# A change to a kernel

A Trainium2 kernel in raw Bass. Each change is traced through the code before it is run; then its result is given, and at the end why.

## The inputs

From the reference program:

~~~python
kernel_name = 'mk_adj_preln_d4_adj_r2_c3cbf2'
~~~

The reference program's inputs, by name, type and shape:

~~~text
x: float32 [64, 128, 256]
adj: float32 [128, 128]
L0_gnn_Wq: float32 [256, 256]
L0_gnn_Wk: float32 [256, 256]
L0_gnn_Wv: float32 [256, 256]
L1_gnn_W: float32 [256, 256]
L1_gnn_a: float32 [512, 1]
L1_gnn_beta: float32 [1]
L2_gnn_weight: float32 [256, 256]
L2_gnn_bias: float32 [256]
L3_gnn_Wq: float32 [256, 256]
L3_gnn_bq: float32 [256]
L3_gnn_Wk: float32 [256, 256]
L3_gnn_bk: float32 [256]
L3_gnn_Wv: float32 [256, 256]
L3_gnn_bv: float32 [256]
L3_gnn_Wo: float32 [256, 256]
L3_gnn_bo: float32 [256]
~~~

## The kernel

This version passes the check below. Parts that the changes do not touch are left out, as marked.

~~~python
from contextlib import ExitStack
import numpy as np
import concourse.bass as bass
from concourse import mybir
F32 = mybir.dt.float32
F32R = mybir.dt.float32r
ALU = mybir.AluOpType
ACT = mybir.ActivationFunctionType
AX_X = mybir.AxisListType.X
def gnn_stack_kernel(nc, x, adj, w):
    GRAPHS, N, D = x.shape
    PAIRS = GRAPHS // 2
    C = D // 128
    HEADS = 8
    HD = D // HEADS
    R = 128 // HD
    EPS = 1e-5
    ALPHA = 0.2
    QSCALE = float(HD) ** -0.5
    out = w["out"]
    assert N == 128 and C == 2 and HD == 32 and GRAPHS % 2 == 0
    with ExitStack() as ctx:
        def sb(name, shape, dt=F32):
            return ctx.enter_context(nc.sbuf_tensor(name, shape, dt))
        def sem(name):
            return ctx.enter_context(nc.semaphore(name))
        bank = [ctx.enter_context(nc.psum_tensor(f"bank{i}", [128, 512], F32)) for i in range(8)]
        xs = sb("xs", [128, GRAPHS, D])
        ident = sb("ident", [128, 128])
        ones = sb("ones", [128, 128])
        adj_sb = sb("adj_sb", [128, N])
        m_qk = [sb(f"m_qk{k}", [128, C, D], F32R) for k in range(2)]
        wv0T = [sb(f"wv0T{k}", [128, C, D], F32R) for k in range(2)]
        w1 = sb("w1", [128, C, D + 2])
        beta = sb("beta", [128, 1])
        nadjT = sb("nadjT", [128, N])
        w2 = [sb(f"w2_{k}", [128, C, D], F32R) for k in range(2)]
        rows = sb("rows", [128, 3, D])
        mbias = sb("mbias", [128, N])
        wq3 = [sb(f"wq3_{k}", [128, C, D], F32R) for k in range(2)]
# ... lines 41 to 52 left out
        xn = sb("xn", [128, 2, D])
        xn2 = sb("xn2", [128, 2, D])
        hT = sb("hT", [128, C, 2, N])
        hTs = [sb(f"hTs{k}", [128, C, 2, N], F32R) for k in range(2)]
        yTs = [[sb(f"yTs{b}{k}", [128, C, 2, N], F32R) for k in range(2)] for b in range(2)]
        tT = sb("tT", [128, C, 2, N])
        val = sb("val", [128, 2, D + 2])
        val1 = sb("val1", [128, 2, D + 2])
        relm = sb("relm", [128, 2, N])
        relsq = sb("relsq", [128, 2, N])
        norm2 = sb("norm2", [128, 2])
        rnorm = sb("rnorm", [128, 2])
        wide = [sb(f"wide{g}", [128, HEADS, N]) for g in range(2)]
        prob = [sb(f"prob{g}", [128, HEADS, N]) for g in range(2)]
# ... lines 67 to 71 left out
        adj_pair = adj_sb[:, :].unsqueeze(1).to_broadcast([128, 2, N])
        mbias_pair = mbias[:, :].unsqueeze(1).to_broadcast([128, 2, N])
        def x_of(p, g):
            return xs[:, bass.ds(2 * p + g, 1), :].rearrange("p a d -> p (a d)")
        def x_pair(p):
            return xs[:, bass.ds(2 * p, 2), :]
        def since(n):
            return max(n, 0) if isinstance(n, int) else n
        def layer_norm_stats(dve, p, dve_step, stats_ready, b=0):
            for g in range(2):
                ins = nc.vector.bn_stats(stats[:, b, g, :], x_of(p, g))
            ins.then_inc(dve_step, 1)
            dve.wait_ge(dve_step, 1)
            dve.wait_ge(dve_step, 2 * p + 1)
            for g in range(2):
                ins = nc.vector.bn_aggr(mv[:, b, g, :], stats[:, b, g, :])
            ins.then_inc(dve_step, 1)
            dve.wait_ge(dve_step, 2 * p + 2)
            nc.vector.tensor_scalar(nmean[:, b, :], mv[:, b, :, 0], -1.0, None, ALU.mult)
            nc.vector.tensor_scalar(vare[:, b, :], mv[:, b, :, 1], EPS, None, ALU.add).then_inc(stats_ready, 1)
        def inverse_root(pool, p, stats_ready, rstd_ready, b=0):
            pool.wait_ge(stats_ready, p + 1)
            nc.gpsimd.tensor_tensor(rstd[:, b, :], vare[:, b, :], mhalf[:, :], ALU.pow).then_inc(rstd_ready, 1)
        def root_and_shift(pool, p, stats_ready, rstd_ready, shift_ready, b=0):
            inverse_root(pool, p, stats_ready, rstd_ready, b)
            pool.wait_ge(rstd_ready, p + 1)
            nc.gpsimd.tensor_tensor(shift[:, b, :], nmean[:, b, :], rstd[:, b, :], ALU.mult).then_inc(shift_ready, 1)
        wld = sem("c_weights_loaded")
        c_id0, c_id1, c_ident, c_ones = sem("c_id0"), sem("c_id1"), sem("c_ident"), sem("c_ones")
# ... lines 101 to 103 left out
        with ExitStack() as cctx:
            wq0 = cctx.enter_context(nc.sbuf_tensor("wq0", [128, C, D], F32))
            wk0 = cctx.enter_context(nc.sbuf_tensor("wk0", [128, C, D], F32))
            wv0 = cctx.enter_context(nc.sbuf_tensor("wv0", [128, C, D], F32))
            w1T = cctx.enter_context(nc.sbuf_tensor("w1T", [128, C, D], F32))
            a12 = cctx.enter_context(nc.sbuf_tensor("a12", [128, 2, C], F32))
            row1 = cctx.enter_context(nc.sbuf_tensor("row1", [1, 3 * D + 2], F32))
            deg = cctx.enter_context(nc.sbuf_tensor("deg", [128, 6], F32))
            adjn = cctx.enter_context(nc.sbuf_tensor("adjn", [128, N], F32))
            raw = [cctx.enter_context(nc.sbuf_tensor(f"raw{k}", [128, C, D], F32)) for k in range(5)]
            with nc.Block() as block:
                @block.sync
                def _(sp):
                    w1_cols = w1[:, :, 0:D]
                    for dst, src in ((wq0, w["L0_gnn_Wq"]), (wk0, w["L0_gnn_Wk"]), (wv0, w["L0_gnn_Wv"]),
                                     (w1_cols, w["L1_gnn_W"]), (raw[0], w["L2_gnn_weight"]),
                                     (raw[1], w["L3_gnn_Wq"]), (raw[2], w["L3_gnn_Wk"]), (raw[3], w["L3_gnn_Wv"]),
                                     (raw[4], w["L3_gnn_Wo"])):
                        sp.dma_start(dst if dst is w1_cols else dst[:, :, :], src.rearrange("(c p) n -> p c n", p=128)).then_inc(wld, 16)
                    sp.dma_start(adj_sb[:, :], adj).then_inc(wld, 16)
                    with nc.allow_non_contiguous_dma("columns of small vectors"):
                        sp.dma_start(a12[:, :, :].rearrange("p k c -> p (k c)"), w["L1_gnn_a"].rearrange("(k p) o -> p (k o)", p=128)).then_inc(wld, 16)
                        sp.dma_start(bq[:, :], w["L3_gnn_bq"].rearrange("(c p) -> p c", p=128)).then_inc(wld, 16)
                        sp.dma_start(bk[:, :], w["L3_gnn_bk"].rearrange("(c p) -> p c", p=128)).then_inc(wld, 16)
                    for k, name in enumerate(("L2_gnn_bias", "L3_gnn_bv", "L3_gnn_bo")):
                        sp.dma_start(row1[0:1, k * D:(k + 1) * D], w[name].rearrange("(o n) -> o n", o=1)).then_inc(wld, 16)
                    sp.dma_start(row1[0:1, 3 * D:3 * D + 1], w["L1_gnn_beta"].rearrange("(o n) -> o n", o=1)).then_inc(wld, 16)
                LOADED = 16 * 17
# ... lines 132 to 135 left out
                def _(pool):
                    nc.gpsimd.memset(ones[:, :], 1.0).then_inc(c_ones, 1)
                    nc.gpsimd.memset(mhalf[:, :], -0.5).then_inc(c_mhalf, 1)
                    nc.gpsimd.memset(ident[:, :], 0.0).then_inc(c_id0, 1)
                    pool.wait_ge(c_id0, 1)
                    nc.gpsimd.affine_select(out=ident[:, :], in_=ident[:, :], compare_op=ALU.not_equal, fill=1.0,
                                            base=0, pattern=[[-1, 128]], channel_multiplier=1).then_inc(c_ident, 1)
                    pool.wait_ge(c_mhalf, 1)
                    pool.wait_ge(c_step, 2)
                    nc.gpsimd.tensor_tensor(deg[:, 4:5], deg[:, 2:3], mhalf[:, 0:1], ALU.pow).then_inc(c_root, 1)
                @block.tensor
                def _(pe):
                    pe.wait_ge(wld, LOADED)
                    pe.wait_ge(c_ones, 1)
                    for d in range(C):
                        for e in range(C):
# ... lines 152 to 172 left out
                    ins.then_inc(c_pe, 1)
                    pe.wait_ge(c_dve, 2)
                    nc.tensor.transpose(bank[6][:, 0:N], adjn[:, :], ident[:, :]).then_inc(c_pe, 1)
                @block.vector
                def _(dve):
                    dve.wait_ge(wld, LOADED)
                    dve.wait_ge(c_pe, 3)
                    nc.vector.tensor_copy(w1T[:, :, :], bank[4][:, :].rearrange("p (c n) -> p c n", c=C)).then_inc(c_dve, 1)
                    nc.vector.tensor_copy(rows[:, 0:2, :], bank[1][:, :].rearrange("p (c n) -> p c n", c=2))
                    nc.vector.tensor_copy(rows[:, 2, :], bank[2][:, 0:D])
                    nc.vector.tensor_copy(beta[:, :], bank[2][:, D:D + 1])
                    nc.vector.tensor_scalar(mbias[:, :], adj_sb[:, :], -1.0, 1e9, ALU.add, ALU.mult)
                    nc.vector.tensor_scalar(bq[:, :], bq[:, :], QSCALE, None, ALU.mult)
                    nc.vector.tensor_reduce(deg[:, 0:1], adj_sb[:, :], AX_X, ALU.add).then_inc(c_step, 1)
                    dve.wait_ge(c_step, 1)
                    nc.vector.tensor_scalar(deg[:, 1:2], deg[:, 0:1], 0.0, None, ALU.is_gt)
                    nc.vector.tensor_scalar(deg[:, 2:3], deg[:, 0:1], float(np.finfo(np.float32).tiny), None,
                                            ALU.max).then_inc(c_step, 1)
                    dve.wait_ge(c_root, 1)
                    nc.vector.tensor_tensor(deg[:, 3:4], deg[:, 1:2], deg[:, 4:5], ALU.mult).then_inc(c_step, 1)
                    dve.wait_ge(c_step, 3)
                    nc.vector.tensor_scalar(adjn[:, :], adj_sb[:, :], deg[:, 3:4], None, ALU.mult).then_inc(c_dve, 1)
                    dve.wait_ge(c_pe, 5)
                    nc.vector.tensor_copy(w1[:, :, D:D + 2], bank[5][:, 0:2 * C].rearrange("p (c k) -> p c k", c=C))
                    nc.vector.tensor_scalar(nadjT[:, :], bank[6][:, 0:N], deg[:, 3:4], None, ALU.mult).then_inc(c_dve, 1)
                    for k, (parts, src) in enumerate(splits):
                        dve.wait_ge(c_high, k + 1)
                        nc.vector.tensor_tensor(parts[1][:, :, :], src, parts[0][:, :, :].bitcast(F32), ALU.subtract)
                    dve.wait_ge(c_dve, 3)
                @block.scalar
                def _(act):
                    act.wait_ge(wld, LOADED)
                    act.wait_ge(c_pe, 3)
                    for parts, src in splits:
                        nc.scalar.copy(parts[0][:, :, :], src).then_inc(c_high, 1)
        def transposes(pe_ps):
            for c in range(C):
# ... lines 210 to 212 left out
            return ins
        def node_product(ps_g, weight, g):
            for c in range(C):
                ins = nc.tensor.matmul(ps_g, hT[:, c, g, :], weight[:, c, :], start=(c == 0), stop=(c == C - 1))
            return ins
        PARTS = ((0, 0), (0, 1), (1, 0))
# ... lines 219 to 235 left out
        xn_ready, tr_done, hT_ready = sem("l0_xn_ready"), sem("l0_tr_done"), sem("l0_hT_ready")
# ... lines 237 to 240 left out
        stats_ready, rstd_ready = sem("l0_stats_ready"), sem("l0_rstd_ready")
        out_done, x_done, dstep = sem("l0_out_done"), sem("l0_x_done"), sem("l0_dve_step")
        HT, TT, VV, RR, NO, OO = bank[0:6]
        with nc.Block() as block:
            @block.sync
            def _(sp):
                sp.dma_start(xs[:, 0:2, :], x[0:2, :, :].rearrange("g n d -> n g d")).then_inc(x_loaded, 16)
                with sp.Fori(1, PAIRS) as p:
                    sp.wait_ge(x_loaded, 16 * p)
                    sp.dma_start(x_pair(p), x[bass.ds(2 * p, 2), :, :].rearrange("g n d -> n g d")).then_inc(x_loaded, 16)
            @block.tensor
            def _(pe):
                def turn(p):
                    pe.wait_ge(xn_ready, p + 1)
                    pe.wait_ge(hT_ready, since(p))
                    transposes(HT).then_inc(tr_done, 1)
# ... lines 257 to 287 left out
                def step(p):
                    t_product(p)
                    turn(p + 1)
                    values(p)
                    relation(p)
                    outputs(p - 1)
# ... lines 294 to 302 left out
            def _(act):
                def relu_high(p):
                    act.wait_ge(tr_done, p + 1)
                    act.wait_ge(v_done, since(p))
                    nc.scalar.activation(hT_high, HT[:, :], ACT.Relu).then_inc(high_ready, 1)
                def relu_T(p):
                    act.wait_ge(low_ready, p + 1)
                    act.wait_ge(rel_done, since(p))
                    nc.scalar.activation(hT_flat, HT[:, :], ACT.Relu).then_inc(hT_ready, 1)
                def copy_t(p):
                    act.wait_ge(t_done, p + 1)
                    nc.scalar.copy(tT[:, :, :, :].rearrange("p c g n -> p (c g n)"), TT[:, :]).then_inc(tT_ready, 1)
                def copy_v(p):
                    act.wait_ge(v_done, p + 1)
                    act.wait_ge(out_done, since(p))
                    nc.scalar.copy(val[:, :, 0:D], VV[:, :].rearrange("p (g n) -> p g n", g=2)).then_inc(v_ready, 1)
                relu_high(0)
                relu_T(0)
                copy_t(0)
                relu_high(1)
                copy_v(0)
                relu_T(1)
                with act.Fori(1, PAIRS - 1) as p:
                    copy_t(p)
                    relu_high(p + 1)
                    copy_v(p)
                    relu_T(p + 1)
                copy_t(PAIRS - 1)
                copy_v(PAIRS - 1)
            @block.gpsimd
            def _(pool):
                def squares(p):
                    pool.wait_ge(relm_ready, p + 1)
                    nc.gpsimd.tensor_tensor(relsq[:, :, :], relm[:, :, :], relm[:, :, :], ALU.mult).then_inc(relsq_ready, 1)
                def inverse_norm(p):
                    pool.wait_ge(n2_ready, p + 1)
                    nc.gpsimd.tensor_tensor(rnorm[:, :], norm2[:, :], mhalf[:, :], ALU.pow).then_inc(rn_ready, 1)
                for p in range(3):
                    inverse_root(pool, p, stats_ready, rstd_ready)
                squares(0)
                with pool.Fori(1, PAIRS - 2) as p:
                    inverse_root(pool, p + 2, stats_ready, rstd_ready)
                    squares(p)
                    inverse_norm(p - 1)
                for p in range(PAIRS - 2, PAIRS):
                    squares(p)
                    inverse_norm(p - 1)
                inverse_norm(PAIRS - 1)
            @block.vector
            def _(dve):
                def statistics(p):
                    dve.wait_ge(x_loaded, 16 * p + 16)
                    layer_norm_stats(dve, p, dstep, stats_ready)
                def normalise(p):
                    dve.wait_ge(rstd_ready, p + 1)
                    dve.wait_ge(tr_done, since(p))
                    for g in range(2):
                        ins = nc.vector.tensor_scalar(xn[:, g, :], x_of(p, g), mv[:, 0, g, 0:1], rstd[:, 0, g:g + 1],
                                                      ALU.subtract, ALU.mult)
                    ins.then_inc(xn_ready, 1)
                def low_part(p):
                    dve.wait_ge(high_ready, p + 1)
                    nc.vector.scalar_tensor_tensor(hT_low, HT[:, :], 0.0, hT_high.bitcast(F32), ALU.max,
                                                   ALU.subtract).then_inc(low_ready, 1)
                def mask(p):
                    dve.wait_ge(rel_done, p + 1)
                    dve.wait_ge(out_done, since(p))
                    nc.vector.tensor_tensor(relm[:, :, :], RR[:, 0:2 * N].rearrange("p (g n) -> p g n", g=2),
                                            adj_pair, ALU.mult).then_inc(relm_ready, 1)
                def copy_norm2(p):
                    dve.wait_ge(out_done, p + 1)
                    nc.vector.tensor_copy(norm2[:, :], NO[:, 0:2]).then_inc(n2_ready, 1)
                def update(p):
                    dve.wait_ge(rn_ready, p + 1)
                    for g in range(2):
                        ins = nc.vector.scalar_tensor_tensor(x_of(p, g), OO[:, g * D:(g + 1) * D], rnorm[:, g:g + 1],
                                                             x_of(p, g), ALU.mult, ALU.add)
                    ins.then_inc(x_done, 1)
                for p in range(2):
                    statistics(p)
                    normalise(p)
                    low_part(p)
                statistics(2)
                normalise(2)
                mask(0)
                with dve.Fori(1, PAIRS - 2) as p:
                    low_part(p + 1)
                    statistics(p + 2)
                    normalise(p + 2)
                    mask(p)
                    copy_norm2(p - 1)
                    update(p - 1)
                for p in range(PAIRS - 2, PAIRS):
                    if p + 1 < PAIRS:
                        low_part(p + 1)
                    mask(p)
                    copy_norm2(p - 1)
                    update(p - 1)
                copy_norm2(PAIRS - 1)
                update(PAIRS - 1)
                dve.wait_ge(x_done, PAIRS)
        xn_ready, tr_done, hT_ready = sem("l1_xn_ready"), sem("l1_tr_done"), sem("l1_hT_ready")
        h_done, val_ready, diag_ready, e_done = sem("l1_h_done"), sem("l1_val_ready"), sem("l1_diag_ready"), sem("l1_e_done")
        e_ready, em_ready, nmax_ready = sem("l1_e_ready"), sem("l1_em_ready"), sem("l1_nmax_ready")
        prob_ready, pt_done, pt_ready, att_done = sem("l1_prob_ready"), sem("l1_pt_done"), sem("l1_pt_ready"), sem("l1_att_done")
        rinv_ready, bh_ready, u_ready, umin_ready = sem("l1_rinv_ready"), sem("l1_bh_ready"), sem("l1_u_ready"), sem("l1_umin_ready")
        eu_ready, elu_ready, x_done, dstep = sem("l1_eu_ready"), sem("l1_elu_ready"), sem("l1_x_done"), sem("l1_dve_step")
        leaky_ready = sem("l1_leaky_ready")
        stats_ready, rstd_ready, shift_ready = sem("l1_stats_ready"), sem("l1_rstd_ready"), sem("l1_shift_ready")
        HT, HG, PT, EE, UU = bank[0], (bank[1], bank[2]), bank[3], bank[4], bank[5]
        valb = [val, val1]
        bh = [wide[b][:, 0:4, :].rearrange("p a n -> p (a n)").rearrange("p (g d) -> p g d", g=2) for b in range(2)]
        u_sb = wide[0][:, 4:8, :].rearrange("p a n -> p (a n)")
        umin = wide[1][:, 4:8, :].rearrange("p a n -> p (a n)")
        eu = prob[0][:, 0:4, :].rearrange("p a n -> p (a n)")
        elu = prob[0][:, 4:8, :].rearrange("p a n -> p (a n)")
        e_sb, em, p1, p1T = (prob[1][:, 2 * k:2 * k + 2, :] for k in range(4))
        diag, el = tT[:, 0, :, :], tT[:, 1, :, :]
        nmax, rsum, rinv = small[:, 0:2], small[:, 2:4], small[:, 4:6]
        with nc.Block() as block:
            @block.tensor
            def _(pe):
                def turn(p):
                    pe.wait_ge(xn_ready, p + 1)
                    transposes(HT).then_inc(tr_done, 1)
                def product(p):
                    pe.wait_ge(hT_ready, p + 1)
                    pe.wait_ge(val_ready, since(p))
                    for g in range(2):
                        ins = node_product(HG[g][:, 0:D + 2], w1, g)
                    ins.then_inc(h_done, 1)
                def turn_prob(p):
                    pe.wait_ge(prob_ready, p + 1)
                    pe.wait_ge(pt_ready, since(p))
                    for g in range(2):
                        ins = nc.tensor.transpose(PT[:, g * N:(g + 1) * N], p1[:, g, :], ident[:, :])
                    ins.then_inc(pt_done, 1)
                def spread(p):
                    pe.wait_ge(diag_ready, p + 1)
                    pe.wait_ge(e_ready, since(p))
                    nc.tensor.matmul(EE[:, 0:2 * N], ones[:, :], diag.rearrange("p g n -> p (g n)"),
                                     start=True, stop=True).then_inc(e_done, 1)
                def attend(p, b):
                    pe.wait_ge(pt_ready, p + 1)
                    pe.wait_ge(u_ready, since(p))
                    for g in range(2):
                        ins = nc.tensor.matmul(UU[:, g * D:(g + 1) * D], p1T[:, g, :], valb[b][:, g, 0:D], start=True, stop=True)
                    ins.then_inc(att_done, 1)
                def step(p, b, first=False, last=False):
                    product(p)
                    if not last:
                        turn(p + 1)
                    if not first:
                        turn_prob(p - 1)
                    spread(p)
                    if not first:
                        attend(p - 1, 1 - b)
                turn(0)
                step(0, 0, first=True)
                step(1, 1)
                with pe.Fori(1, PAIRS // 2 - 1) as j:
                    for b in range(2):
                        step(2 * j + b, b)
                step(PAIRS - 2, 0)
                step(PAIRS - 1, 1, last=True)
                turn_prob(PAIRS - 1)
                attend(PAIRS - 1, 1)
            @block.scalar
            def _(act):
                def normalise(p, b):
                    act.wait_ge(shift_ready, p + 1)
                    act.wait_ge(tr_done, since(p))
                    for g in range(2):
                        ins = nc.scalar.activation(xn[:, g, :], x_of(p, g), ACT.Relu, bias=shift[:, b, g:g + 1],
                                                   scale=rstd[:, b, g:g + 1])
                    ins.then_inc(xn_ready, 1)
                def copy_hT(p):
                    act.wait_ge(tr_done, p + 1)
                    act.wait_ge(h_done, since(p))
                    nc.scalar.copy(hT_flat, HT[:, :]).then_inc(hT_ready, 1)
                def copy_h(p, b):
                    act.wait_ge(h_done, p + 1)
                    act.wait_ge(att_done, since(p - 1))
                    act.wait_ge(bh_ready, since(p - 1))
                    for g in range(2):
                        ins = nc.scalar.copy(valb[b][:, g, :], HG[g][:, 0:D + 2])
                    ins.then_inc(val_ready, 1)
                def add_s1(p, b):
                    act.wait_ge(e_done, p + 1)
                    act.wait_ge(leaky_ready, since(p))
                    for g in range(2):
                        ins = nc.scalar.activation(e_sb[:, g, :], EE[:, g * N:(g + 1) * N], ACT.Identity,
                                                   bias=valb[b][:, g, D:D + 1])
                    ins.then_inc(e_ready, 1)
                def softmax_exp(p):
                    act.wait_ge(nmax_ready, p + 1)
                    act.wait_ge(pt_done, since(p))
                    act.wait_ge(rinv_ready, since(p))
                    for g in range(2):
                        ins = nc.scalar.activation(p1[:, g, :], em[:, g, :], ACT.Exp, bias=nmax[:, g:g + 1],
                                                   accum_out=rsum[:, g:g + 1])
                    ins.then_inc(prob_ready, 1)
                def elu_exp(p):
                    act.wait_ge(umin_ready, p + 1)
                    act.wait_ge(elu_ready, since(p))
                    nc.scalar.activation(eu, umin, ACT.Exp).then_inc(eu_ready, 1)
                def step(p, b, lag=2, last=False, norms=True):
                    if lag >= 2:
                        elu_exp(p - 2)
                    copy_h(p, b)
                    if not last:
                        copy_hT(p + 1)
                    add_s1(p, b)
                    if norms:
                        normalise(p + 2, b)
                    softmax_exp(p)
                normalise(0, 0)
                copy_hT(0)
                normalise(1, 1)
                step(0, 0, lag=0)
                step(1, 1, lag=1)
# ... lines 524 to 528 left out
                step(PAIRS - 2, 0, norms=False)
                step(PAIRS - 1, 1, last=True, norms=False)
                elu_exp(PAIRS - 2)
                elu_exp(PAIRS - 1)
            @block.gpsimd
            def _(pool):
                def diagonal(p, b):
                    pool.wait_ge(val_ready, p + 1)
                    pool.wait_ge(e_done, since(p))
                    for g in range(2):
                        ins = nc.gpsimd.tensor_tensor(diag[:, g, :], ident[:, :], valb[b][:, g, D + 1:D + 2].to_broadcast([128, N]), ALU.mult)
                    ins.then_inc(diag_ready, 1)
                def beta_h(p, b):
                    pool.wait_ge(u_ready, since(p - 1))
                    nc.gpsimd.tensor_tensor(bh[b], valb[b][:, :, 0:D], beta[:, :].unsqueeze(2).to_broadcast([128, 2, D]), ALU.mult).then_inc(bh_ready, 1)
                def add(p):
                    pool.wait_ge(elu_ready, p + 1)
                    nc.gpsimd.tensor_tensor(x_pair(p), x_pair(p), elu.rearrange("p (g d) -> p g d", g=2),
                                            ALU.add).then_inc(x_done, 1)
                def step(p, b, lag=2, norms=True):
                    diagonal(p, b)
                    beta_h(p, b)
                    if norms:
                        root_and_shift(pool, p + 3, stats_ready, rstd_ready, shift_ready, 1 - b)
                    if lag >= 2:
                        add(p - 2)
                for p in range(3):
                    root_and_shift(pool, p, stats_ready, rstd_ready, shift_ready, p % 2)
                step(0, 0, lag=0)
                step(1, 1, lag=1)
                with pool.Fori(1, PAIRS // 2 - 2) as j:
                    for b in range(2):
                        step(2 * j + b, b)
                for p in range(PAIRS - 4, PAIRS):
                    step(p, p % 2, norms=p + 3 < PAIRS)
                add(PAIRS - 2)
                add(PAIRS - 1)
            @block.vector
            def _(dve):
                def norm(p, b):
                    dve.wait_ge(xn_ready, since(p - 1))
                    layer_norm_stats(dve, p, dstep, stats_ready, b)
                def copy_pT(p):
# ... lines 572 to 579 left out
                def mask_max(p):
                    dve.wait_ge(e_ready, p + 1)
                    nc.vector.scalar_tensor_tensor(el, e_sb, ALPHA, e_sb, ALU.mult, ALU.max).then_inc(leaky_ready, 1)
                    dve.wait_ge(leaky_ready, p + 1)
                    dve.wait_ge(prob_ready, since(p))
                    nc.vector.tensor_tensor(em, el, adj_pair, ALU.mult).then_inc(em_ready, 1)
                    dve.wait_ge(em_ready, p + 1)
                    nc.vector.tensor_reduce(nmax, em, AX_X, ALU.max, negate=True).then_inc(nmax_ready, 1)
                def gather(p, b):
                    dve.wait_ge(att_done, p + 1)
# ... lines 590 to 597 left out
                    dve.wait_ge(eu_ready, since(p))
                    nc.vector.tensor_scalar(umin, u_sb, 0.0, None, ALU.min).then_inc(umin_ready, 1)
                def step(p, b, lag=2, norms=True):
                    if lag >= 2:
                        gather(p - 2, b)
                    if norms:
                        norm(p + 3, 1 - b)
                    if lag >= 1:
                        copy_pT(p - 1)
                    if lag >= 2:
                        elu_max(p - 2)
                    mask_max(p)
# ... lines 610 to 626 left out
        xn_ready, yt_done, yt_ready, out_done = sem("l2_xn_ready"), sem("l2_yt_done"), sem("l2_yt_ready"), sem("l2_out_done")
        bias_done, x_done, dstep = sem("l2_bias_done"), sem("l2_x_done"), sem("l2_dve_step")
        stats_ready, rstd_ready, shift_ready = sem("l2_stats_ready"), sem("l2_rstd_ready"), sem("l2_shift_ready")
        high_ready = sem("l2_high_ready")
        YT, OO = bank[0:2], bank[2:4]
# ... lines 632 to 634 left out
        with nc.Block() as block:
            @block.tensor
            def _(pe):
                def gather(p, b):
                    pe.wait_ge(xn_ready, p + 1)
                    pe.wait_ge(yt_ready, since(p - 1))
                    for c in range(C):
                        for g in range(2):
                            ins = nc.tensor.matmul(YT[b][:, (2 * c + g) * N:(2 * c + g + 1) * N],
                                                   xnb[b][:, g, c * 128:(c + 1) * 128], nadjT[:, :], start=True, stop=True)
                    ins.then_inc(yt_done, 1)
                def outputs(p, b):
                    pe.wait_ge(yt_ready, p + 1)
                    pe.wait_ge(x_done, since(p - 1))
                    for g in range(2):
                        ins = split_product(OO[b][:, g * D:(g + 1) * D], lambda k, c: yTs[b][k][:, c, g, :],
                                            lambda k, c: w2[k][:, c, :])
                    ins.then_inc(out_done, 1)
                gather(0, 0)
                for p in range(1, 4):
                    gather(p, p % 2)
                    outputs(p - 1, (p - 1) % 2)
                with pe.Fori(2, PAIRS // 2) as j:
                    for b in range(2):
                        gather(2 * j + b, b)
                        outputs(2 * j + b - 1, 1 - b)
                outputs(PAIRS - 1, 1)
            @block.scalar
            def _(act):
                def normalise(p, b):
                    act.wait_ge(shift_ready, p + 1)
                    act.wait_ge(yt_done, since(p - 1))
                    for g in range(2):
                        ins = nc.scalar.activation(xnb[b][:, g, :], x_of(p, g), ACT.Relu, bias=shift[:, b, g:g + 1],
                                                   scale=rstd[:, b, g:g + 1])
                    ins.then_inc(xn_ready, 1)
                def copy_high(p, b):
                    act.wait_ge(yt_done, p + 1)
                    act.wait_ge(out_done, since(p - 1))
                    nc.scalar.copy(yT_high[b], YT[b][:, :]).then_inc(high_ready, 1)
                normalise(0, 0)
                normalise(1, 1)
                for p in range(2):
                    copy_high(p, p)
                    normalise(p + 2, p)
                with act.Fori(1, PAIRS // 2 - 1) as j:
                    for b in range(2):
                        copy_high(2 * j + b, b)
                        normalise(2 * j + b + 2, b)
                copy_high(PAIRS - 2, 0)
                copy_high(PAIRS - 1, 1)
            @block.gpsimd
            def _(pool):
                def add_bias(p):
                    pool.wait_ge(xn_ready, p + 1)
                    nc.gpsimd.tensor_tensor(x_pair(p), x_pair(p), rows[:, 0:1, :].to_broadcast([128, 2, D]),
                                            ALU.add).then_inc(bias_done, 1)
                for p in range(3):
                    root_and_shift(pool, p, stats_ready, rstd_ready, shift_ready, p % 2)
                add_bias(0)
                root_and_shift(pool, 3, stats_ready, rstd_ready, shift_ready, 1)
                add_bias(1)
                with pool.Fori(2, PAIRS // 2) as j:
                    for b in range(2):
                        root_and_shift(pool, 2 * j + b, stats_ready, rstd_ready, shift_ready, b)
                        add_bias(2 * j + b - 2)
                add_bias(PAIRS - 2)
                add_bias(PAIRS - 1)
            @block.vector
            def _(dve):
                def norm(p, b):
                    dve.wait_ge(xn_ready, since(p - 1))
                    layer_norm_stats(dve, p, dstep, stats_ready, b)
                def low_part(p, b):
                    dve.wait_ge(high_ready, p + 1)
                    nc.vector.tensor_tensor(yT_low[b], YT[b][:, :], yT_high[b].bitcast(F32), ALU.subtract).then_inc(yt_ready, 1)
                def update(p, b):
                    dve.wait_ge(out_done, p + 1)
                    dve.wait_ge(bias_done, p + 1)
                    nc.vector.tensor_tensor(x_pair(p), OO[b][:, :].rearrange("p (g d) -> p g d", g=2), x_pair(p),
                                            ALU.add).then_inc(x_done, 1)
                for p in range(3):
                    norm(p, p % 2)
                low_part(0, 0)
                norm(3, 1)
                low_part(1, 1)
                with dve.Fori(1, PAIRS // 2 - 1) as j:
                    for b in range(2):
                        norm(2 * j + b + 2, b)
                        low_part(2 * j + b, b)
                        update(2 * j + b - 2, b)
                for p in range(PAIRS - 2, PAIRS):
                    low_part(p, p % 2)
                    update(p - 2, p % 2)
                update(PAIRS - 2, 0)
                update(PAIRS - 1, 1)
        xn_ready, tr_done = sem("l3_xn_ready"), sem("l3_tr_done")
        q_done, q_ready, k_done, k_ready = sem("l3_q_done"), sem("l3_q_ready"), sem("l3_k_done"), sem("l3_k_ready")
        v_done, v_ready, s_done, s_masked = sem("l3_v_done"), sem("l3_v_ready"), sem("l3_s_done"), sem("l3_s_masked")
# ... lines 734 to 737 left out
        stats_ready, rstd_ready = sem("l3_stats_ready"), sem("l3_rstd_ready")
        bias_done, dstep, stored = sem("l3_bias_done"), sem("l3_dve_step"), sem("l3_stored")
        SS, PT, OT, TQ = bank[0:4], bank[4:6], bank[6], bank[7]
        VV, KY = PT
# ... lines 742 to 744 left out
        with nc.Block() as block:
            @block.tensor
            def _(pe):
                def turn(p):
                    pe.wait_ge(xn_ready, p + 1)
                    pe.wait_ge(q_ready, since(p))
                    transposes(TQ).then_inc(tr_done, 1)
# ... lines 752 to 768 left out
                def turn_prob(t, g, values, outputs):
                    for half in range(2):
                        pe.wait_ge(prob_ready, 2 * t + half + 1)
                        if half == 0:
                            pe.wait_ge(v_ready, values)
                        else:
                            pe.wait_ge(x_done, outputs)
                        for k in range(4):
                            ins = nc.tensor.transpose(PT[half][:, k * N:(k + 1) * N], prob[g][:, 4 * half + k, :], ident[:, :])
                        ins.then_inc(pt_done, 1)
                def attend(t, g):
                    pe.wait_ge(o_ready, since(t))
                    for half in range(2):
                        pe.wait_ge(pt_ready, 2 * t + half + 1)
                        for r in range(2 * half, 2 * half + 2):
                            for c in range(C):
                                h = c * R + r
                                ins = nc.tensor.matmul(OT[HD * r:HD * (r + 1), c * N:(c + 1) * N],
                                                       val[:, g, HD * h:HD * (h + 1)], probT[:, r * C + c, :], start=True, stop=True)
                    ins.then_inc(o_done, 1)
                def project_o(p):
# ... lines 790 to 793 left out
                    ins.then_inc(y_done, 1)
                def pair(p, first=False, last=False):
                    pe.wait_ge(q_ready, p + 1)
                    pe.wait_ge(k_ready, p + 1)
# ... lines 798 to 830 left out
            def _(act):
                def relu_high(p):
                    act.wait_ge(tr_done, p + 1)
                    act.wait_ge(v_done, since(2 * p))
                    nc.scalar.activation(hT_high, TQ[:, :], ACT.Relu).then_inc(high_ready, 1)
# ... lines 836 to 854 left out
                def copy_o(t, g):
                    act.wait_ge(o_done, t + 1)
                    nc.scalar.copy(oTs[0][:, g, :, :].rearrange("p c n -> p (c n)"), OT[:, 0:D]).then_inc(o_high_ready, 1)
                def pair(p, first=False, last=False):
                    if not first:
                        copy_pT(2 * p - 1)
# ... lines 861 to 882 left out
            def _(pool):
                def add_bias(p):
                    pool.wait_ge(xn_ready, p + 1)
                    nc.gpsimd.tensor_tensor(x_pair(p), x_pair(p), rows[:, 2:3, :].to_broadcast([128, 2, D]),
                                            ALU.add).then_inc(bias_done, 1)
                def divide(t, g, half):
                    pool.wait_ge(rinv_ready, 2 * t + half + 1)
                    heads = slice(4 * half, 4 * half + 4)
                    nc.gpsimd.tensor_tensor(prob[g][:, heads, :], prob[g][:, heads, :],
                                            rinv[g][:, heads].unsqueeze(2).to_broadcast([128, 4, N]),
                                            ALU.mult).then_inc(prob_ready, 1)
                def pair(p, norms=True):
                    add_bias(p)
                    divide(2 * p, 0, 0)
                    divide(2 * p, 0, 1)
                    divide(2 * p + 1, 1, 0)
                    if norms:
                        inverse_root(pool, p + 2, stats_ready, rstd_ready)
                    divide(2 * p + 1, 1, 1)
                inverse_root(pool, 0, stats_ready, rstd_ready)
                inverse_root(pool, 1, stats_ready, rstd_ready)
                with pool.Fori(0, PAIRS - 2) as p:
                    pair(p)
                pair(PAIRS - 2, norms=False)
                pair(PAIRS - 1, norms=False)
            @block.vector
            def _(dve):
                def normalise(p):
                    dve.wait_ge(rstd_ready, p + 1)
                    dve.wait_ge(tr_done, since(p))
                    for g in range(2):
                        ins = nc.vector.tensor_scalar(xn[:, g, :], x_of(p, g), mv[:, 0, g, 0:1], rstd[:, 0, g:g + 1],
                                                      ALU.subtract, ALU.mult)
                    ins.then_inc(xn_ready, 1)
                def copy_k(p):
                    dve.wait_ge(k_done, p + 1)
# ... lines 919 to 922 left out
                def copy_v(t, g):
                    dve.wait_ge(v_done, t + 1)
                    nc.vector.tensor_tensor(val[:, g, 0:D], VV[:, 0:D], rows[:, 1, :], ALU.add).then_inc(v_ready, 1)
                def mask_max(t, g):
                    for half in range(2):
# ... lines 928 to 933 left out
                        nc.vector.tensor_reduce(nmax[g][:, 4 * half:4 * half + 4], wide[g][:, 4 * half:4 * half + 4, :],
                                                AX_X, ALU.max, negate=True).then_inc(nmax_ready, 1)
                def inverse(t, g, half):
                    dve.wait_ge(exp_done, 2 * t + half + 1)
# ... lines 938 to 943 left out
                def low_o(t, g):
                    dve.wait_ge(o_high_ready, t + 1)
                    nc.vector.tensor_tensor(oTs[1][:, g, :, :], OT[:, 0:D].rearrange("p (c n) -> p c n", c=C),
                                            oTs[0][:, g, :, :].bitcast(F32), ALU.subtract).then_inc(o_ready, 1)
                def update(p):
                    dve.wait_ge(y_done, p + 1)
                    dve.wait_ge(bias_done, p + 1)
                    nc.vector.tensor_tensor(x_pair(p), KY[:, :].rearrange("p (g d) -> p g d", g=2), x_pair(p),
                                            ALU.add).then_inc(x_done, 1)
                def pair(p, first=False, last=False, norms=True):
                    mask_max(2 * p, 0)
                    if not first:
# ... lines 956 to 990 left out
            def _(sp):
                with sp.Fori(0, PAIRS) as p:
                    sp.wait_ge(x_done, 1)
                    sp.wait_ge(x_done, p + 1)
                    sp.dma_start(out[bass.ds(2 * p, 2), :, :].rearrange("g n d -> n g d"), x_pair(p)).then_inc(stored, 16)
                sp.wait_ge(stored, 16 * PAIRS)
_INS = ["x", "adj", "L0_gnn_Wq", "L0_gnn_Wk", "L0_gnn_Wv", "L1_gnn_W", "L1_gnn_a", "L1_gnn_beta", "L2_gnn_weight",
        "L2_gnn_bias", "L3_gnn_Wq", "L3_gnn_bq", "L3_gnn_Wk", "L3_gnn_bk", "L3_gnn_Wv", "L3_gnn_bv", "L3_gnn_Wo", "L3_gnn_bo"]
def kernel(**inputs):
# ... lines 1000 to 1005 left out
    for name in _INS:
        a = _np.ascontiguousarray(inputs[name])
        arrays[f"in_{name}_dram"] = a
        aps[name] = nc.dram_tensor(f"in_{name}_dram", a.shape, _mybir.dt.from_np(a.dtype), kind="ExternalInput").ap()
    aps["out"] = nc.dram_tensor("out_0_dram", inputs["x"].shape, _mybir.dt.from_np(_np.dtype("float32")),
# ... lines 1011 to 1015 left out
~~~

## The check

Each version is built for the chip and then run in the instruction-level simulator with its race detector on. The run must end, and the outputs must be finite and agree with the reference within bounds. A version can fail by a data race, a semaphore race, a deadlock, NaN or inf, wrong values, a read of memory that it has not written, or a refusal by the build. The simulator fills memory that was never written with NaN and refuses most reads of bytes that still belong to an earlier tile.

## Change 1, to the kernel above

~~~diff
--- before.py
+++ after.py
@@ -31,7 +31,8 @@
         adj_sb = sb("adj_sb", [128, N])
         m_qk = [sb(f"m_qk{k}", [128, C, D], F32R) for k in range(2)]
         wv0T = [sb(f"wv0T{k}", [128, C, D], F32R) for k in range(2)]
-        w1 = sb("w1", [128, C, D + 2])
+        w1 = sb("w1", [128, C, D + 1])
+        wa2 = sb("wa2", [128, C, N])
         beta = sb("beta", [128, 1])
         nadjT = sb("nadjT", [128, N])
         w2 = [sb(f"w2_{k}", [128, C, D], F32R) for k in range(2)]
@@ -56,8 +57,8 @@
         hTs = [sb(f"hTs{k}", [128, C, 2, N], F32R) for k in range(2)]
         yTs = [[sb(f"yTs{b}{k}", [128, C, 2, N], F32R) for k in range(2)] for b in range(2)]
         tT = sb("tT", [128, C, 2, N])
-        val = sb("val", [128, 2, D + 2])
-        val1 = sb("val1", [128, 2, D + 2])
+        val = sb("val", [128, 2, D + 1])
+        val1 = sb("val1", [128, 2, D + 1])
         relm = sb("relm", [128, 2, N])
         relsq = sb("relsq", [128, 2, N])
         norm2 = sb("norm2", [128, 2])
@@ -77,18 +78,24 @@
             return xs[:, bass.ds(2 * p, 2), :]
         def since(n):
             return max(n, 0) if isinstance(n, int) else n
-        def layer_norm_stats(dve, p, dve_step, stats_ready, b=0):
+        def moments(dve, p, dve_step, b=0):
             for g in range(2):
                 ins = nc.vector.bn_stats(stats[:, b, g, :], x_of(p, g))
             ins.then_inc(dve_step, 1)
+        def mean_variance(dve, p, dve_step, b=0):
             dve.wait_ge(dve_step, 1)
             dve.wait_ge(dve_step, 2 * p + 1)
             for g in range(2):
                 ins = nc.vector.bn_aggr(mv[:, b, g, :], stats[:, b, g, :])
             ins.then_inc(dve_step, 1)
+        def root_argument(dve, p, dve_step, stats_ready, b=0):
             dve.wait_ge(dve_step, 2 * p + 2)
             nc.vector.tensor_scalar(nmean[:, b, :], mv[:, b, :, 0], -1.0, None, ALU.mult)
             nc.vector.tensor_scalar(vare[:, b, :], mv[:, b, :, 1], EPS, None, ALU.add).then_inc(stats_ready, 1)
+        def layer_norm_stats(dve, p, dve_step, stats_ready, b=0):
+            moments(dve, p, dve_step, b)
+            mean_variance(dve, p, dve_step, b)
+            root_argument(dve, p, dve_step, stats_ready, b)
         def inverse_root(pool, p, stats_ready, rstd_ready, b=0):
             pool.wait_ge(stats_ready, p + 1)
             nc.gpsimd.tensor_tensor(rstd[:, b, :], vare[:, b, :], mhalf[:, :], ALU.pow).then_inc(rstd_ready, 1)
@@ -176,6 +183,7 @@
                 @block.vector
                 def _(dve):
                     dve.wait_ge(wld, LOADED)
+                    dve.wait_ge(c_ones, 1)
                     dve.wait_ge(c_pe, 3)
                     nc.vector.tensor_copy(w1T[:, :, :], bank[4][:, :].rearrange("p (c n) -> p c n", c=C)).then_inc(c_dve, 1)
                     nc.vector.tensor_copy(rows[:, 0:2, :], bank[1][:, :].rearrange("p (c n) -> p c n", c=2))
@@ -193,7 +201,9 @@
                     dve.wait_ge(c_step, 3)
                     nc.vector.tensor_scalar(adjn[:, :], adj_sb[:, :], deg[:, 3:4], None, ALU.mult).then_inc(c_dve, 1)
                     dve.wait_ge(c_pe, 5)
-                    nc.vector.tensor_copy(w1[:, :, D:D + 2], bank[5][:, 0:2 * C].rearrange("p (c k) -> p c k", c=C))
+                    nc.vector.tensor_copy(w1[:, :, D:D + 1], bank[5][:, 0:2 * C:2].unsqueeze(2))
+                    for c in range(C):
+                        nc.vector.tensor_scalar(wa2[:, c, :], ones[:, :], bank[5][:, 2 * c + 1:2 * c + 2], None, ALU.mult)
                     nc.vector.tensor_scalar(nadjT[:, :], bank[6][:, 0:N], deg[:, 3:4], None, ALU.mult).then_inc(c_dve, 1)
                     for k, (parts, src) in enumerate(splits):
                         dve.wait_ge(c_high, k + 1)
@@ -325,8 +335,8 @@
                 with act.Fori(1, PAIRS - 1) as p:
                     copy_t(p)
                     relu_high(p + 1)
+                    relu_T(p + 1)
                     copy_v(p)
-                    relu_T(p + 1)
                 copy_t(PAIRS - 1)
                 copy_v(PAIRS - 1)
             @block.gpsimd
@@ -339,12 +349,13 @@
                     nc.gpsimd.tensor_tensor(rnorm[:, :], norm2[:, :], mhalf[:, :], ALU.pow).then_inc(rn_ready, 1)
                 for p in range(3):
                     inverse_root(pool, p, stats_ready, rstd_ready)
+                inverse_root(pool, 3, stats_ready, rstd_ready)
                 squares(0)
-                with pool.Fori(1, PAIRS - 2) as p:
-                    inverse_root(pool, p + 2, stats_ready, rstd_ready)
+                with pool.Fori(1, PAIRS - 3) as p:
                     squares(p)
                     inverse_norm(p - 1)
-                for p in range(PAIRS - 2, PAIRS):
+                    inverse_root(pool, p + 3, stats_ready, rstd_ready)
+                for p in range(PAIRS - 3, PAIRS):
                     squares(p)
                     inverse_norm(p - 1)
                 inverse_norm(PAIRS - 1)
@@ -384,25 +395,28 @@
                     low_part(p)
                 statistics(2)
                 normalise(2)
+                statistics(3)
                 mask(0)
-                with dve.Fori(1, PAIRS - 2) as p:
+                with dve.Fori(1, PAIRS - 3) as p:
                     low_part(p + 1)
-                    statistics(p + 2)
+                    mask(p)
                     normalise(p + 2)
-                    mask(p)
                     copy_norm2(p - 1)
+                    statistics(p + 3)
                     update(p - 1)
-                for p in range(PAIRS - 2, PAIRS):
+                for p in range(PAIRS - 3, PAIRS):
                     if p + 1 < PAIRS:
                         low_part(p + 1)
                     mask(p)
+                    if p + 2 < PAIRS:
+                        normalise(p + 2)
                     copy_norm2(p - 1)
                     update(p - 1)
                 copy_norm2(PAIRS - 1)
                 update(PAIRS - 1)
                 dve.wait_ge(x_done, PAIRS)
         xn_ready, tr_done, hT_ready = sem("l1_xn_ready"), sem("l1_tr_done"), sem("l1_hT_ready")
-        h_done, val_ready, diag_ready, e_done = sem("l1_h_done"), sem("l1_val_ready"), sem("l1_diag_ready"), sem("l1_e_done")
+        h_done, val_ready, e_done = sem("l1_h_done"), sem("l1_val_ready"), sem("l1_e_done")
         e_ready, em_ready, nmax_ready = sem("l1_e_ready"), sem("l1_em_ready"), sem("l1_nmax_ready")
         prob_ready, pt_done, pt_ready, att_done = sem("l1_prob_ready"), sem("l1_pt_done"), sem("l1_pt_ready"), sem("l1_att_done")
         rinv_ready, bh_ready, u_ready, umin_ready = sem("l1_rinv_ready"), sem("l1_bh_ready"), sem("l1_u_ready"), sem("l1_umin_ready")
@@ -417,7 +431,7 @@
         eu = prob[0][:, 0:4, :].rearrange("p a n -> p (a n)")
         elu = prob[0][:, 4:8, :].rearrange("p a n -> p (a n)")
         e_sb, em, p1, p1T = (prob[1][:, 2 * k:2 * k + 2, :] for k in range(4))
-        diag, el = tT[:, 0, :, :], tT[:, 1, :, :]
+        el = tT[:, 1, :, :]
         nmax, rsum, rinv = small[:, 0:2], small[:, 2:4], small[:, 4:6]
         with nc.Block() as block:
             @block.tensor
@@ -429,7 +443,7 @@
                     pe.wait_ge(hT_ready, p + 1)
                     pe.wait_ge(val_ready, since(p))
                     for g in range(2):
-                        ins = node_product(HG[g][:, 0:D + 2], w1, g)
+                        ins = node_product(HG[g][:, 0:D + 1], w1, g)
                     ins.then_inc(h_done, 1)
                 def turn_prob(p):
                     pe.wait_ge(prob_ready, p + 1)
@@ -438,10 +452,11 @@
                         ins = nc.tensor.transpose(PT[:, g * N:(g + 1) * N], p1[:, g, :], ident[:, :])
                     ins.then_inc(pt_done, 1)
                 def spread(p):
-                    pe.wait_ge(diag_ready, p + 1)
                     pe.wait_ge(e_ready, since(p))
-                    nc.tensor.matmul(EE[:, 0:2 * N], ones[:, :], diag.rearrange("p g n -> p (g n)"),
-                                     start=True, stop=True).then_inc(e_done, 1)
+                    for c in range(C):
+                        ins = nc.tensor.matmul(EE[:, 0:2 * N], wa2[:, c, :], hT[:, c, :, :].rearrange("p g n -> p (g n)"),
+                                               start=(c == 0), stop=(c == C - 1))
+                    ins.then_inc(e_done, 1)
                 def attend(p, b):
                     pe.wait_ge(pt_ready, p + 1)
                     pe.wait_ge(u_ready, since(p))
@@ -450,11 +465,11 @@
                     ins.then_inc(att_done, 1)
                 def step(p, b, first=False, last=False):
                     product(p)
-                    if not last:
-                        turn(p + 1)
                     if not first:
                         turn_prob(p - 1)
                     spread(p)
+                    if not last:
+                        turn(p + 1)
                     if not first:
                         attend(p - 1, 1 - b)
                 turn(0)
@@ -478,14 +493,14 @@
                     ins.then_inc(xn_ready, 1)
                 def copy_hT(p):
                     act.wait_ge(tr_done, p + 1)
-                    act.wait_ge(h_done, since(p))
+                    act.wait_ge(e_done, since(p))
                     nc.scalar.copy(hT_flat, HT[:, :]).then_inc(hT_ready, 1)
                 def copy_h(p, b):
                     act.wait_ge(h_done, p + 1)
                     act.wait_ge(att_done, since(p - 1))
                     act.wait_ge(bh_ready, since(p - 1))
                     for g in range(2):
-                        ins = nc.scalar.copy(valb[b][:, g, :], HG[g][:, 0:D + 2])
+                        ins = nc.scalar.copy(valb[b][:, g, :], HG[g][:, 0:D + 1])
                     ins.then_inc(val_ready, 1)
                 def add_s1(p, b):
                     act.wait_ge(e_done, p + 1)
@@ -510,9 +525,9 @@
                     if lag >= 2:
                         elu_exp(p - 2)
                     copy_h(p, b)
+                    add_s1(p, b)
                     if not last:
                         copy_hT(p + 1)
-                    add_s1(p, b)
                     if norms:
                         normalise(p + 2, b)
                     softmax_exp(p)
@@ -532,13 +547,8 @@
                 elu_exp(PAIRS - 1)
             @block.gpsimd
             def _(pool):
-                def diagonal(p, b):
+                def beta_h(p, b):
                     pool.wait_ge(val_ready, p + 1)
-                    pool.wait_ge(e_done, since(p))
-                    for g in range(2):
-                        ins = nc.gpsimd.tensor_tensor(diag[:, g, :], ident[:, :], valb[b][:, g, D + 1:D + 2].to_broadcast([128, N]), ALU.mult)
-                    ins.then_inc(diag_ready, 1)
-                def beta_h(p, b):
                     pool.wait_ge(u_ready, since(p - 1))
                     nc.gpsimd.tensor_tensor(bh[b], valb[b][:, :, 0:D], beta[:, :].unsqueeze(2).to_broadcast([128, 2, D]), ALU.mult).then_inc(bh_ready, 1)
                 def add(p):
@@ -546,7 +556,6 @@
                     nc.gpsimd.tensor_tensor(x_pair(p), x_pair(p), elu.rearrange("p (g d) -> p g d", g=2),
                                             ALU.add).then_inc(x_done, 1)
                 def step(p, b, lag=2, norms=True):
-                    diagonal(p, b)
                     beta_h(p, b)
                     if norms:
                         root_and_shift(pool, p + 3, stats_ready, rstd_ready, shift_ready, 1 - b)
@@ -720,9 +729,13 @@
                 low_part(1, 1)
                 with dve.Fori(1, PAIRS // 2 - 1) as j:
                     for b in range(2):
-                        norm(2 * j + b + 2, b)
-                        low_part(2 * j + b, b)
-                        update(2 * j + b - 2, b)
+                        p = 2 * j + b
+                        dve.wait_ge(xn_ready, p + 1)
+                        moments(dve, p + 2, dstep, b)
+                        low_part(p, b)
+                        mean_variance(dve, p + 2, dstep, b)
+                        update(p - 2, b)
+                        root_argument(dve, p + 2, dstep, stats_ready, b)
                 for p in range(PAIRS - 2, PAIRS):
                     low_part(p, p % 2)
                     update(p - 2, p % 2)
~~~

### Trace

**Step 1. Hunks in order.**
- `w1` and `val`/`val1` shrink from D + 2 to D + 1 columns; a new SBUF tensor `wa2` is [128, C, N].
- `layer_norm_stats` is split into `moments`, `mean_variance` and `root_argument`.
- The constants block gains `dve.wait_ge(c_ones, 1)`, a stepped read of `bank[5]`, and two `tensor_scalar` writes of `wa2`.
- L0 ACT: `relu_T(p + 1)` moves ahead of `copy_v(p)`.
- L0 pool and DVE: statistics run one pair further ahead, and `mask(p)` comes before `normalise(p + 2)`.
- L1: `diag`, `diag_ready` and `diagonal` go. `spread` multiplies `wa2` by `hT` into `EE` (bank 4). `turn(p + 1)` follows `spread(p)`.
- L1 ACT: `copy_hT` waits on `e_done`, and `add_s1(p)` moves directly behind `copy_h(p)`. L1 pool: `beta_h` takes over the `val_ready` wait.
- L2 DVE: the norm of p + 2 is interleaved with `low_part(p)` and `update(p - 2)`.

**Step 2. Is `wa2` right and legal?** `bank[5]` holds column 2c + k. The old copy put k = 0 in column D and k = 1 in D + 1. `0:2 * C:2` picks columns 0 and 2, and `unsqueeze(2)` gives [128, 2, 1], which matches `w1[:, :, D:D + 1]`. `wa2` takes columns 1 and 3, so k = 1. The per-partition scalar is fp32 in PSUM and the tensor input is SBUF; the Trainium skill's PSUM page says pointer scalars do not count against the one-PSUM-input limit. `ones` is closed by the new `c_ones` wait, and `bank[5]` by `dve.wait_ge(c_pe, 5)`. The last instruction of that group, `nadjT`, still carries the third `c_dve` increment. The lines that fill `bank[5]` are left out, but the old copy fixes their layout.

**Step 3. Does `spread` compute the same number?** The old form gave EE[i, j] = s2_j, from ones times a diagonal. The new one sums over d and c of `wa2[d, c, i] * hT[d, c, g, j]`. Since `wa2` is constant in i, this is h_j · (W a2) = s2_j. Stationary is [128, 128], moving [128, 256], the output 1 KiB of bank 4, and the start flag is on c = 0 only. Values agree up to rounding.

**Step 4. L0 statistics.** DVE prologue: statistics 0, 1, 2, then 3 after `normalise(2)`. Pool runs roots 0 to 3 before `squares(0)`. Trip p = 1: `normalise(3)` wants rstd_ready 4, which root 3 gives; `statistics(4)` lets the pool run root 4 at the end of its trip 1. Last trip, p = PAIRS - 4: statistics and root PAIRS - 1. Tail p = PAIRS - 3 normalises PAIRS - 1, and no later tail trip normalises. Does root 3 overwrite `rstd[:, 0]` under `normalise(2)`? Its `stats_ready` 4 is raised by a DVE instruction behind `normalise(2)`, and the Vector queue is strict FIFO. `vare` for pair 3 is written after `normalise(2)` waited for rstd_ready 3, so root 2 has read it.

**Step 5. L0 waits in the new order.** `mask(p)` wants rel_done p + 1 and out_done p, from PE step p. `turn(p + 1)` there wants xn_ready p + 2, given by DVE trip p - 1, and hT_ready p + 1, given by `relu_T(p)`. `relu_T(p + 1)` wants low_ready p + 2 from the head of DVE trip p. No printed cycle appears. One open point: `hT_ready` p + 2 no longer implies that `copy_v(p)` has read `VV`. Whether `values` waits on `v_ready` is in left-out lines, so nothing is concluded.

**Step 6. L1 `hT` and bank 0.** `copy_hT(p + 1)` overwrites `hT`, read by `product(p)` and `spread(p)`. It waits for e_done p + 1, and matmuls complete in program order, so both readers are done. `turn(p + 1)` overwrites `HT` after `product(p)` waited for hT_ready p + 1. That closes both.

**Step 7. What did the removed `diag_ready` wait carry?** The old chain was `copy_h(p)` → val_ready p + 1 → `diagonal(p)` → diag_ready p + 1 → `spread(p)` → e_done p + 1 → `add_s1(p)`. The last reads `bias=valb[b][:, g, D:D + 1]`, which `copy_h(p)` wrote on the same engine. Does any chain remain? Trip p = 0, b = 0:
- `copy_h(0)` waits h_done 1, writes `val` g = 0 and g = 1, then raises val_ready to 1.
- `add_s1(0)` waits e_done 1 and leaky_ready 0.
- PE: `product(0)` waits hT_ready 1 and val_ready 0; `spread(0)` waits e_ready 0. So e_done 1 can arrive before or while `copy_h(0)` runs.

No wait for val_ready 1 lies on the path to `add_s1(0)`.

**Step 8. A middle trip.** For p = 4, `add_s1(4)` waits e_done 5 and leaky_ready 4. PE before `spread(4)` waits val_ready 4, prob_ready 4, pt_ready 3 and e_ready 4. All of those come from pair 3 or earlier; val_ready 5 is on none. The last pair, PAIRS - 1, is alike, since `step` has the same order.

**Step 9. Does queue order on ScalarE close it?** The Vector engine page says that under relaxed ordering an intermediate used by the next operation as a per-partition scalar is read stale, and it reports the same for a ScalarE accumulator output used as `scale`. Here the g = 1 copy is directly followed by the g = 0 activation, then the g = 1 activation. The measured intervening-op relief is not a semaphore. The printed code elsewhere guards same-engine reads of fresh results, such as `dve.wait_ge(leaky_ready, p + 1)` and `dve.wait_ge(em_ready, p + 1)`. FIFO issue does not make the write visible, so the access is unordered.

**Step 10. Remaining places.** `beta_h` keeps val_ready p + 1. The reuse of `valb[b]` by `copy_h(p)` is behind bh_ready and att_done p - 1. In L2, `moments` keeps the old xn_ready p + 1 wait. `update(p - 2)` wants bias_done p - 1, which needs the pool's root p with stats_ready p + 1, and xn_ready p - 1, which the trip's own xn_ready p + 1 wait covers; the new order has no cycle. SBUF grows by about 1 KiB; the total cannot be formed.

**Step 11. Weighing.** The ScalarE read-after-write on `val`/`val1` column D, between `copy_h(p)` and `add_s1(p)`, is unordered on every schedule from pair 0. The `VV` point rests on unseen lines and ranks below it. The forecast is that the race detector reports the read of `valb` as a data race.

Verdict before the run: it fails with a data race (chance of passing: 8 in 100).

### Result

The version failed with a data race.

~~~text
RaceCondition: Single-core race (core 0)
READ(val) without proper synchronization with prior op WRITE(val) which is Activation instruction #141, but this READ is only synchronized with Activation instructions through #138.
Prior Instruction I-866 : ACT TensorCopy wait:S[l1_bh_ready]>=0 out=[dt.float32@val_set:[[514, 128], [1, 257]]] in=[dt.float32@bank1_set:[[512, 128], [1, 257]]] 
Current Instruction I-870 : ACT Activation wait:S[l1_leaky_ready]>=0 out=[dt.float32@prob1_set:[[1024, 128], [1, 128]]] in=[dt.float32@bank4_set:[[512, 128], [1, 128]], dt.float32@val_set+256:[[514, 128], [1, 1]], 1, 0] func=ActivationFunctionType.Identity 
~~~

## Trying a fix

Step 7 found this fault. `I-866` is the g = 0 copy of `copy_h(0)`, #141, and `I-870` the first `add_s1(0)` activation, reading `val_set+256`, column D. Its synchronization reaches only #138. A repair must make `add_s1(p)` wait for `val_ready` p + 1; no other printed read lost that order.

~~~diff
--- before.py
+++ after.py
@@ -504,4 +504,5 @@
                     ins.then_inc(val_ready, 1)
                 def add_s1(p, b):
+                    act.wait_ge(val_ready, p + 1)
                     act.wait_ge(e_done, p + 1)
                     act.wait_ge(leaky_ready, since(p))
~~~

The g = 1 copy of `copy_h(p)` raises `val_ready` to p + 1, so the new wait puts both copies before either bias read. That increment stands ahead of the wait in ScalarE's own queue and depends on nothing behind it, so no deadlock arises. No space or count changes. The remaining risk is a fault hidden later in the run, chiefly in the interleaved L2 norm, or in left-out lines; the printed waits there hold, so passing is favoured. Chance of passing: 90 in 100.

The patched version passed the check.

The run confirms that the wait in `add_s1` closes the reported race and that L2 and the left-out lines hide no fault the check sees; no chip ran it. The patch cures the fault and keeps all of the change, giving up only overlap between `copy_h(p)`'s end and `add_s1(p)`. "A repair must make `add_s1(p)` wait" is too strong: `pe.wait_ge(val_ready, p + 1)` in `spread(p)` would order it through `e_done`; not run.

## Why change 1 failed

Queue order on ScalarE does not order a read after a write of the same engine; that rule comes from the message. Before the change the detour through `diagonal(p, b)` on the pool and `spread(p)` on TensorE protected the bias read.

The Trainium skill's VectorE page reports a ScalarE accumulator output read stale as the next op's `scale`. Here one ScalarE instruction stands between writer and reader, so whether a chip reads a stale bias is open; not run.

The trace in hindsight. The forecast was right. Step 7 decided it, by following `val_ready` through the removed `diag_ready` wait; step 8 showed the same gap on a middle trip, and step 9 refused queue order as a cure. The recounted figures agree: `val_ready` 1 for pair 0, and for pair 4 waits of 4, 4, 3 and 4 on the PE before `spread(4)`. Step 8's list leaves out `hT_ready` 5, which `product(4)` also waits for; `copy_hT(4)` raises it ahead of `copy_h(4)` in ScalarE's queue, so the gap stands. Step 5 left open whether `copy_v(p)` has read `VV` before `values` rewrites it; those lines are left out. The patched version keeps that order and passes, so the check finds no fault there. Step 2 also rested on the unseen lines that fill `bank[5]`; the pass supports its layout.

To carry over. When a change removes a stage that carried a semaphore chain, list every later read or write that the chain ordered, reads on the writer's own engine included, and find what still orders each. A read of a fresh result needs a completion wait, direct or through another engine, or a drain.
